# A change to a kernel

A Trainium2 kernel in raw Bass. Each change is traced through the code before it is run; then its result is given, and at the end why.

## The inputs

From the reference program:

~~~python
kernel_name = 'mk_flamingo_gated_d2_seqx_r4_74d05b'
~~~

The reference program's inputs, by name, type and shape:

~~~text
x: float32 [8, 256, 256]
ctx_512: float32 [8, 120, 128]
g_xattn: float32 [2]
g_ffn: float32 [2]
L0_xattn_Wq: float32 [256, 256]
L0_xattn_bq: float32 [256]
L0_xattn_Wk: float32 [128, 256]
L0_xattn_bk: float32 [256]
L0_xattn_Wv: float32 [128, 256]
L0_xattn_bv: float32 [256]
L0_ffn_gate_w: float32 [12, 256]
L0_ffn_expert_bias: float32 [12]
L0_ffn_w1: float32 [8, 512, 256]
L0_ffn_w2: float32 [8, 256, 512]
L1_xattn_Wq: float32 [256, 256]
L1_xattn_bq: float32 [256]
L1_xattn_Wk: float32 [128, 256]
L1_xattn_bk: float32 [256]
L1_xattn_Wv: float32 [128, 256]
L1_xattn_bv: float32 [256]
L1_xattn_Wo: float32 [256, 256]
L1_xattn_bo: float32 [256]
L1_ffn_weight: float32 [256, 256]
L1_ffn_bias: float32 [256]
~~~

## The kernel

This version passes the check below. Parts that the changes do not touch are left out, as marked.

~~~python
import itertools
from contextlib import ExitStack
import concourse.bass as bass
import numpy as np
from concourse import mybir
ALU = mybir.AluOpType
ACT = mybir.ActivationFunctionType
AX = mybir.AxisListType.X
F32, F32R, BF16, F16, I32 = (mybir.dt.float32, mybir.dt.float32r, mybir.dt.bfloat16, mybir.dt.float16,
                             mybir.dt.int32)
P = 128
B, S, D = 8, 256, 256
LK = 120
U = S // P
TILES = B * U
C = D // P
E_ALL, E_FFN, FF = 12, 8, 512
# ... lines 18 to 23 left out
BLOCKS = 2 * TILES + E_FFN - 1
PAIRS = (BLOCKS + 1) // 2
# ... lines 26 to 54 left out
def build(nc, x, ctxT, wq0T, wk0, wv0, bq0, bk0, bv0, gateT, gbias, wmoe, wq1, wk1, wv1, wo1,
          bq1, bk1, bv1, bo1, wfT, bf, gains, c_ident, c_tri, c_count, c_token, c_head, out):
    ctx = ExitStack()
    with ctx:
# ... lines 59 to 64 left out
        bank = [two[i // 2][:, i % 2 * 512:i % 2 * 512 + 512] for i in range(8)]
# ... lines 66 to 77 left out
        slot_i = sb("slot_i", [P, BLOCKS], I32)
        goal_i = sb("goal_i", [P, BLOCKS], I32)
# ... lines 80 to 122 left out
        before = sb("before", [P, E_FFN, E_FFN], F32, con)
# ... lines 124 to 165 left out
        cols_are = sb("cols_are", [P, BLOCKS, 2], F16, rt)
        onerow = sb("onerow", [P, 2, 4, P, 2], F16, rt)
        onecol = sb("onecol", [P, TILES, BLOCKS, 2], F16, rt)
        tokcol = sb("tokcol", [P, TILES, BLOCKS, 2], F16, rt)
        cmp = sb("cmp", [P, BLOCKS + 4, E_FFN - 1], F32, rt)
        blk = sb("blk", [P, BLOCKS + 4], F32, rt)
        blks = sb("blks", [P, 2, PAIRS], F32, rt)
        spare = sb("spare", [P, 2], F32, rt)
        second = sb("second", [P, BLOCKS], F32, rt)
        unused = sb("unused", [P, BLOCKS], F32, rt)
# ... lines 176 to 253 left out
        split_h, split_l, split_d = sems("split_h split_l split_d")
# ... lines 255 to 259 left out
        (x2_ok, st2_ok, var2_ok, rstd2_ok, xn2_ok, xt_done, xt_ok, q_done, q_ok, ql_ok, kp_ok, know_ok, v_ok,
         sel_ok, s_done, max_ok, nmx_ok, nt_done, nmT_ok, st_done, e_ok, pv_done2, vT_ok, w_done, o_ok, ot_done, oT_ok,
         bo_ok, bv_done, wo_done, x3_ok, var3_ok, rstd3_ok, xn3_ok, amax_ok, vT_last, xc3_last, rowmax_ok,
         y_half, act_half, pe_half, dve_half, pool_half) = sems(
# ... lines 264 to 266 left out
            "y_half act_half pe_half dve_half pool_half")
# ... lines 268 to 278 left out
        def live(i, k, n):
            return not isinstance(i, int) or 0 <= 2 * i + k + n < BLOCKS
# ... lines 281 to 317 left out
        def _(sp):
# ... lines 319 to 352 left out
            sp.wait_ge(y_done, BLOCKS)
            sp.dma_start(bf_sb[:], bf.partition_broadcast(3)).then_inc(bf_in, 16)
            for k in range(2):
                sp.wait_ge(y_stored[k], 16 * ((BLOCKS + 1 - k) // 2))
# ... lines 357 to 369 left out
        def _(pool):
# ... lines 371 to 397 left out
            def low(j):
                pool.wait_ge(split_h, j + 1)
# ... lines 400 to 431 left out
            for n in range(BLOCKS):
                if n + AHEAD < BLOCKS:
# ... lines 434 to 457 left out
            pool.wait_ge(y_done, BLOCKS)
# ... lines 459 to 462 left out
            pool.wait_ge(dve_half, 1)
# ... lines 464 to 476 left out
        def _(act):
# ... lines 478 to 523 left out
            def high(j):
# ... lines 525 to 528 left out
                nc.scalar.activation(wh[:, c], wl[:, c].bitcast(F32), ACT.Copy).then_inc(split_h, 1)
# ... lines 530 to 563 left out
            nc.scalar.activation(cols_are[:], count[:, 0:BLOCKS].unsqueeze(2).to_broadcast([P, BLOCKS, 2]), ACT.Copy,
                                 scale=float(P))
# ... lines 566 to 627 left out
            def norm_first_half():
                act.wait_ge(dve_half, 1)
# ... lines 630 to 783 left out
        def _(dve):
            own = Chain(dve, dve_own, dve_tick)
            def norm_stats(b, stat_t, mean_t, less_t, var_t, out_sem):
# ... lines 787 to 794 left out
                dve.tensor_reduce(less_t[:, b, :], mean_t[:, b, :, 0:1], AX, ALU.max, negate=True)
                dve.tensor_reduce(var_t[:, b, :], mean_t[:, b, :, 1:3], AX, ALU.add).then_inc(out_sem, 1)
# ... lines 797 to 807 left out
            def copy_v0(b):
                dve.wait_ge(v0_done, b + 1)
                dve.scalar_tensor_tensor(v0[:, b, 0:D], bank[4][0:LK, 0:D], gain[0:LK, 0:1], bv0g[0:LK, :], ALU.mult,
                                         ALU.add).then_inc(v0_ok, 1)
            def max0_of(b):
                dve.wait_ge(scores_done, b + 1)
                wait(dve, exp_done, b - 1)
                dve.tensor_reduce(negmax[:, b % 2, :], bank[6][:, 0:U * LK].rearrange("p (u k) -> p u k", u=U), AX,
                                  ALU.max, negate=True).then_inc(max_done, 1)
            def add_x1(b):
# ... lines 818 to 821 left out
                for u in range(U):
                    ins = dve.scalar_tensor_tensor(tile_of(b, u), at[:, u, 0:D], rsum[:, u:u + 1], tile_of(b, u), ALU.mult,
                                                   ALU.add)
# ... lines 825 to 832 left out
            def low(j):
                dve.wait_ge(split_h, j + 1)
                c = cols(j, CHUNK)
                dve.tensor_tensor(wl[:, c], wl[:, c].bitcast(F32), wh[:, c], ALU.subtract).then_inc(split_d, 1)
            def logits_of(b):
                dve.wait_ge(logit_done, b + 1)
                dve.tensor_tensor(logit[:, cols(b, U * E_ALL)].rearrange("p (u e) -> p u e", u=U),
                                  bank[5][:, 0:U * GATES].rearrange("p (u e) -> p u e", u=U)[:, :, 0:E_ALL],
                                  gbias_sb[:].rearrange("p (u e) -> p u e", u=U), ALU.add).then_inc(logit_kept, 1)
            dve.wait_ge(set_up, 1)
            def then(ins):
                own.mark(ins)
                own.settle()
# ... lines 846 to 850 left out
            def highest(k, src, i, n):
                then(dve.tensor_reduce(top[:, k, i:n], src[:, i:n], AX, ALU.max))
            def mark_highest(k, src, i, n):
                then(dve.tensor_tensor(eq[:, i:n], src[:, i:n], wide(top[:, k, i:n], E_ALL), ALU.is_equal))
                then(dve.scalar_tensor_tensor(cand[:, i:n], eq[:, i:n], -64.0, over(count[:, 0:E_ALL], n - i), ALU.mult,
                                              ALU.add))
            def keep_first(k, i, n):
                then(dve.tensor_reduce(pick[:, i:n], cand[:, i:n], AX, ALU.min))
                then(dve.tensor_tensor(hot[:, k, i:n], cand[:, i:n], wide(pick[:, i:n], E_ALL), ALU.is_equal))
            def leave(i, n):
                then(dve.scalar_tensor_tensor(left[:, i:n], hot[:, 0, i:n], -3.0e38, lg[:, i:n], ALU.mult, ALU.add))
            for t in range(B + 9):
                if t < B:
                    stats0(t)
                if 0 <= t - 3 < B:
                    copy_bqk(t - 3)
                if t == 3:
                    dve.wait_ge(wv_in, 32)
                    dve.wait_ge(gain_ok, 1)
                    own.mark(dve.tensor_tensor(bv0g[:], bv0_sb[:], gain[:, 0:1].to_broadcast([P, D]), ALU.mult))
                    own.settle()
                    dve.wait_ge(cst_in, IN_CST)
                    dve.tensor_tensor(before[:], over(count[:, 0:E_FFN], E_FFN), wide(count[:, 0:E_FFN], E_FFN),
                                      ALU.is_lt)
                if 0 <= t - 3 < B:
                    copy_v0(t - 3)
                if 0 <= t - 4 < B:
                    max0_of(t - 4)
                if 0 <= t - 8 < B:
                    copy_xT1(t - 8)
                if 0 <= t - 5 < B:
                    add_x1(t - 5)
                if t == 9:
                    dve.wait_ge(gate_in, 32)
                if 0 <= t - 9 < B:
                    logits_of(t - 9)
                if t == B + 6:
                    dve.wait_ge(logit_kept, EARLY // U)
                    highest(0, lg, 0, EARLY)
                    mark_highest(0, lg, 0, EARLY)
                if t == B + 7:
                    keep_first(0, 0, EARLY)
                    leave(0, EARLY)
                    highest(1, left, 0, EARLY)
                if 0 <= t - 5 < B:
                    stats1(t - 5)
                if 0 <= t - 2 < B:
                    copy_kq(t - 2)
                if 0 <= t - VECTOR_FROM < len(VECTOR_LOW):
                    low(VECTOR_LOW[t - VECTOR_FROM])
            dve.memset(pairs[:, TILES, :], 0.0)
            dve.wait_ge(logit_kept, B)
            highest(0, lg, EARLY, TILES)
            mark_highest(0, lg, EARLY, TILES)
            keep_first(0, EARLY, TILES)
            leave(EARLY, TILES)
            highest(1, left, EARLY, TILES)
            dve.tensor_tensor(dif[:], top[:, 1, :], top[:, 0, :], ALU.subtract).then_inc(dif_ok, 1)
            mark_highest(1, left, 0, TILES)
            keep_first(1, 0, TILES)
            dve.tensor_tensor(pairs[:, 0:TILES], hot[:, 0, :, 0:E_FFN], hot[:, 1, :, 0:E_FFN], ALU.add).then_inc(pairs_ok, 1)
            then(dve.tensor_reduce(valid[:].rearrange("p k t -> p (k t)"),
                                   hot[:].rearrange("p k t e -> p (k t) e")[:, :, 0:E_FFN], AX, ALU.add))
            dve.tensor_scalar(prod[:, :, :, E_FFN], valid[:], -1.0, -float(FAR), ALU.add, ALU.mult)
            dve.wait_ge(wf_in, 16)
            dve.tensor_reduce(red[:, 1:2], wf_sb[:], AX, ALU.max, apply_absolute_value=True).then_inc(red_ok, 1)
            for k in range(2):
                dve.wait_ge(xn_stored[k], 16 * (B // 2))
            dve.wait_ge(rank_done, 1)
            ranks = bank[2][:, 0:P].rearrange("p (t e) -> p t e", e=E_FFN)
            then(dve.tensor_scalar(rows_up[:], bank[2][:, P:P + E_FFN], HALF_BLOCK, BLOCK_UP, ALU.add, ALU.add))
            then(dve.scalar_tensor_tensor(ahead[:], over(rows_up[:], E_FFN), -BLOCK_UP, before[:], ALU.add, ALU.mult))
            then(dve.tensor_reduce(first[:], ahead[:], AX, ALU.add))
            then(dve.tensor_tensor(place[:], over(first[:], TILES), ranks, ALU.add))
            then(dve.tensor_tensor(prod[:, :, :, 0:E_FFN], hot[:, :, :, 0:E_FFN],
                                   place[:].unsqueeze(1).to_broadcast([P, 2, TILES, E_FFN]), ALU.mult))
            then(dve.tensor_reduce(pos[:], prod[:].rearrange("p k t e -> p (k t) e"), AX, ALU.add))
            then(dve.tensor_scalar(up[:], pos[:], -HALF_BLOCK, BLOCK_UP, ALU.add, ALU.add))
            dve.tensor_scalar(col[:].rearrange("p t k -> p (t k)"), up[:], -BLOCK_UP, None, ALU.add)
            then(dve.scalar_tensor_tensor(row[:].rearrange("p t k -> p (t k)"), up[:], -BLOCK_UP, pos[:], ALU.add,
                                          ALU.subtract))
            def by_two(ap, n, m):
                return ap.unsqueeze(2).to_broadcast([P, n, m, 2])
            dve.wait_ge(iota_ok, 1)
            then(dve.tensor_tensor(onecol[:], cols_are[:].unsqueeze(1).to_broadcast([P, TILES, BLOCKS, 2]),
                                   by_two(col[:], TILES, BLOCKS), ALU.is_equal))
            then(dve.tensor_tensor(tokcol[:], onecol[:], by_two(token16[:], TILES, BLOCKS), ALU.mult))
            for n in range(4):
                wait(dve, onerow_used, n - 1)
                dve.tensor_tensor(onerow[:, n % 2], rows_are[:].unsqueeze(1).to_broadcast([P, 4, P, 2]),
                                  by_two(row[:, 4 * n:4 * n + 4], 4, P), ALU.is_equal).then_inc(onerow_ok, 1)
# ... lines 942 to 954 stand in the diff
                                               ALU.mult, ALU.add)
# ... lines 956 to 961 stand in the diff
            dve.wait_ge(red_done, 1)
            own.mark(dve.tensor_reduce(red[:, 3:4], bank[4][:, 0:P], AX, ALU.max))
            def weights():
                dve.wait_ge(ex_ok, 1)
                then(dve.tensor_scalar(dif[:], ex[:], 1.0, None, ALU.add))
                then(dve.reciprocal(wgt[:, 0, :], dif[:]))
                then(dve.tensor_tensor(wgt[:, 1, :], wgt[:, 0, :], ex[:], ALU.mult))
                then(dve.tensor_tensor(wval[:], wgt[:], valid[:], ALU.mult))
                then(dve.tensor_scalar(cw[:], wval[:].rearrange("p k t -> p (k t)"), gain[:, 1:2], 0.5, ALU.mult, ALU.mult))
                then(dve.tensor_tensor(wgt[:], wgt[:], wval[:], ALU.subtract))
                then(dve.tensor_tensor(cz[:], wgt[:, 0, :], wgt[:, 1, :], ALU.add))
                then(dve.tensor_scalar(cz[:], cz[:], gain[:, 1:2], None, ALU.mult))
            def scale_of_wf():
                own.settle()
                then(dve.tensor_scalar(red[:, 3:4], red[:, 3:4], 1e-12, None, ALU.max))
                then(dve.reciprocal(red[:, 5:6], red[:, 3:4]))
                then(dve.tensor_scalar(red[:, 7:8], red[:, 5:6], FP8_MAX, FP8_MAX, ALU.mult, ALU.min))
                then(dve.reciprocal(red[:, 9:10], red[:, 7:8]))
            def xl_of(i, k):
                wait(dve, xh_ok, 2 * i + k + 1)
                dve.tensor_tensor(xl[:, k, :], bank[k][:, 0:D], xh[:, k, :], ALU.subtract).then_inc(xl_ok, 1)
            def gate_of(i, k):
                wait(dve, th_ok, 2 * i + k + 1)
                wait(dve, g_done, 2 * i + k - 1)
                dve.scalar_tensor_tensor(gate[:, k, :], th[:], 1.0, bank[2 + k][:], ALU.add, ALU.mult).then_inc(gate_ok, 1)
            def gl_of(i, k):
                wait(dve, gh_ok, 2 * i + k + 1)
                dve.tensor_tensor(gl[:, k, :], bank[4 + k][:], gh[:, k, :], ALU.subtract).then_inc(gl_ok, 1)
            def slot(i, k):
                if live(i, k, 4):
                    xl_of(*ahead_of(i, k, 4))
                if live(i, k, 3):
                    gate_of(*ahead_of(i, k, 3))
                if live(i, k, 2):
                    gl_of(*ahead_of(i, k, 2))
            def pair(i):
                slot(i, 0)
                slot(i, 1)
            def pair_xz(i):
                for k in range(2):
                    slot(i, k)
                    if k == 0:
                        wait_apart(dve, xz_in, 16 * i, dve_tick)
                    t = 2 * i + (k - 2)
                    ins = dve.scalar_tensor_tensor(x_sb[:, cols(t, D)], xz[:, k * D:(k + 1) * D], cz[:, cols(t, 1)],
                                                   x_sb[:, cols(t, D)], ALU.mult, ALU.add)
                ins.then_inc(xz_used, 1)
            slot(-2, 0)
            scale_of_wf()
            slot(-2, 1)
            weights()
            pair(-1)
            pair(0)
            with dve.Fori(1, B + 1) as i:
                pair_xz(i)
            with dve.Fori(B + 1, PAIRS - 3) as i:
                pair(i)
            for i in range(PAIRS - 3, PAIRS):
                pair(i)
            def combine(b, u):
                t = cols(2 * b + u, D)
                if (b, u) == (0, 0):
                    dve.wait_ge(y_half, 16)
                else:
                    dve.wait_ge(y_here[b % 2], 16 * (b // 2 + 1))
                for k in range(2):
                    ins = dve.scalar_tensor_tensor(x_sb[:, t], yg[:, b % 2, k, u, :],
                                                   cw[:, cols((2 * b + u) + k * TILES, 1)], x_sb[:, t], ALU.mult, ALU.add)
                    if k == 0:
                        then(ins)
                ins.then_inc(x2_ok, 1)
            def stats2(b, u):
                dve.wait_ge(x2_ok, 2 * b + u + 1)
                dve.bn_stats(stat2[:, u, :], x_sb[:, cols(2 * b + u, D)]).then_inc(st2_ok, 1)
            def spread(stat_t, mean_t, var_t, less_t, out_sem):
                for u in range(U):
                    ins = dve.bn_aggr(mean_t[:, u, :], stat_t[:, u, :])
                then(ins)
                dve.tensor_scalar(less_t, mean_t[:, :, 0], -1.0, None, ALU.mult)
                dve.tensor_scalar(var_t, mean_t[:, :, 1], EPS, None, ALU.add).then_inc(out_sem, 1)
# ... lines 1042 to 1045 left out
            def spread_half(u, out_sem):
# ... lines 1047 to 1049 left out
                dve.tensor_scalar(var2[:, 0, u:u + 1], mean2[:, 0, u, 1:2], EPS, None, ALU.add).then_inc(out_sem, 1)
            def low_q_half(u, n, q_sem, out_sem):
                dve.wait_ge(q_sem, n)
                for m in range(C):
                    ins = dve.scalar_tensor_tensor(ql[:, 0, m, rows(u)], bank[u][:, m * S + u * P:m * S + u * P + P],
                                                   bq1_sb[:, m:m + 1], qh[:, 0, m, rows(u)], ALU.add, ALU.subtract)
                ins.then_inc(out_sem, 1)
            def low_q(b):
                dve.wait_ge(q_ok, b + 1)
                for m in range(C):
                    ins = dve.scalar_tensor_tensor(ql[:, b % 2, m, :], bank[1][:, m * S:(m + 1) * S], bq1_sb[:, m:m + 1],
                                                   qh[:, b % 2, m, :], ALU.add, ALU.subtract)
                ins.then_inc(ql_ok, 1)
            def maxima(b, u, p):
                dve.wait_ge(s_done, 2 * b + u + 1)
                src = ring(ring_of_scores(b, u) + p)[:].rearrange("p (j n) -> p j n", j=2)[:, :, 0:HG * LK]
                dve.tensor_reduce(nm[:, u, 2 * HG * p:2 * HG * (p + 1)].rearrange("p (j h) -> p j h", j=2),
                                  src.rearrange("p j (h k) -> p j h k", k=LK), AX, ALU.max, negate=True).then_inc(max_ok, 1)
# ... lines 1068 to 1081 left out
            def add_attention(b):
# ... lines 1083 to 1085 left out
                dve.scalar_tensor_tensor(x_sb[:, t], projected(b), gain[:, 2:3], x_sb[:, t], ALU.mult,
                                         ALU.add).then_inc(x3_ok, 1)
            def add_last():
                dve.wait_ge(xn2_ok, B)
                dve.wait_ge(xn3_ok, B - 2)
                for u in range(U):
                    t = cols(2 * (B - 1) + u, D)
                    dve.wait_ge(wo_done, B + u)
                    dve.scalar_tensor_tensor(x_sb[:, t], last_rows(u), gain[:, 2:3], x_sb[:, t], ALU.mult,
                                             ALU.add).then_inc(x3_ok, 1)
# ... lines 1096 to 1106 left out
            def largest_of(b):
                dve.wait_ge(xn3_ok, b + 1)
                dve.tensor_reduce(amx[:, b:b + 1], xn_sb[:, cols(b, U * D)], AX, ALU.max,
                                  apply_absolute_value=True).then_inc(amax_ok, 1)
            def quantise_wf():
# ... lines 1112 to 1114 left out
                then(dve.scalar_tensor_tensor(wf_sb[:], wfe[:].bitcast(F32), LEAST, wf_sb[:], ALU.max, ALU.add))
# ... lines 1116 to 1119 left out
            dve.wait_ge(y_done, BLOCKS)
# ... lines 1121 to 1130 left out
            then(dve.tensor_reduce(own_col[:], heads, AX, ALU.add))
            then(dve.tensor_reduce(own_head[:], own_col[:].rearrange("p j i -> p i j"), AX, ALU.add))
# ... lines 1133 to 1137 left out
            def largest_of_last():
                for u in range(U):
                    dve.wait_ge(xc3_last, u + 1)
                    ins = dve.tensor_reduce(rowmax[:, u:u + 1], xn_sb[:, cols(2 * (B - 1) + u, D)], AX, ALU.max,
# ... lines 1142 to 1153 left out
            spread_half(0, dve_half)
# ... lines 1155 to 1159 left out
            low_q_half(0, 4, act_half, dve_half)
# ... lines 1161 to 1206 left out
            dve.tensor_reduce(red[:, 0:1], amx[:], AX, ALU.max, apply_absolute_value=True).then_inc(red_ok, 1)
            dve.wait_ge(red_done, 2)
            then(dve.tensor_reduce(red[:, 2:3], bank[0][:, 0:P], AX, ALU.max))
# ... lines 1210 to 1216 left out
            def push(b):
                dve.wait_ge(yf_ok, b + 1)
                wait(dve, y8_done, b - 1)
                dve.scalar_tensor_tensor(yt[:, b % 2, :], xn_sb[:, cols(b, U * D)], red[:, 6:7], ym[:, b % 4, :], ALU.mult,
                                         ALU.add).then_inc(yt_ok, 1)
            def add_ffn(b):
                dve.wait_ge(zf_ok, b + 1)
                wait(dve, stored[b % 4], 16 * (b // 4))
                dve.scalar_tensor_tensor(of[:, b % 4, :], zf[:, b % 2, :], gain[:, 3:4], x_sb[:, cols(b, U * D)],
                                         ALU.mult, ALU.add).then_inc(of_ok, 1)
# ... lines 1227 to 1256 left out
        def _(pe):
# ... lines 1258 to 1303 left out
                                        skip_group_check=True)
                ins.then_inc(scores_done, 1)
            def transpose_prob(b):
                pe.wait_ge(exp_done, b + 1)
                wait(pe, probT_copied, b)
                for u in range(U):
                    ins = pe.transpose(bank[0][0:LK, u * P:(u + 1) * P], prob[:, b % 2, u * LK:(u + 1) * LK], ident[:])
                ins.then_inc(probT_done, 1)
            def attend(b):
                pe.wait_ge(probT_copied, b + 1)
                pe.wait_ge(v0_ok, b + 1)
                wait(pe, x1_done, b)
                for u in range(U):
                    ins = pe.matmul(two[1][:, u * 512:u * 512 + D + 1], probT[:, u * P:(u + 1) * P], v0[:, b, :],
                                    start=True, stop=True)
                ins.then_inc(pv_done, 1)
            def transpose_x1(b):
                pe.wait_ge(xq1_ready, b + 1)
                wait(pe, xT1_copied, b)
                pe.wait_ge(v0_ok, min(b + 6, B))
                transposes(bank[4], xq1[:, b % 2, :]).then_inc(xT1_done, 1)
            def gate_of(b):
                pe.wait_ge(xT1_copied, b + 1)
                wait(pe, logit_kept, b)
                if b == 0:
                    pe.wait_ge(kt_ok, B)
                for u in range(U):
                    for c in range(C):
                        ins = pe.matmul(bank[5][:, u * GATES:(u + 1) * GATES], xT1[:, b % 2, c * S + u * P:c * S + u * P + P],
                                        gate_sb[:, c, :], start=(c == 0), stop=(c == C - 1))
                ins.then_inc(logit_done, 1)
            def products1(lo, hi):
                for n, (what, m, h) in list(enumerate(P1))[lo:hi]:
                    wait(pe, p1_act, n - 3)
                    if what == "kt1":
                        ins = pe.matmul(p1_bank(n)[:, 0:HB], wk1_sb[:, m * P:(m + 1) * P], ctxT_sb[:, h * HB:(h + 1) * HB],
                                        start=True, stop=True)
                    else:
                        ins = pe.matmul(p1_bank(n)[0:LK, 0:D], ctxT_sb[:, m * LK:(m + 1) * LK], wv1_sb[:], start=True,
                                        stop=True)
                    ins.then_inc(p1_mm, 1)
            for t in range(B + 9):
                if 0 <= t - 5 < B:
                    attend(t - 5)
                if t == 9:
                    pe.wait_ge(gate_in, 32)
                if t == B + 5:
                    pe.wait_ge(con_in, IN_CON)
                    products1(0, 1)
                if t == B + 7:
                    products1(2, 3)
                if 0 <= t - 9 < B:
                    gate_of(t - 9)
                if t == 2:
                    pe.wait_ge(cst_in, IN_CST)
                    pe.wait_ge(set_up, 1)
                if 0 <= t - 2 < B:
                    transpose_x0(t - 2)
                if t == 2:
                    pe.wait_ge(wq_in, 32)
                if 0 <= t - 2 < B:
                    keys_by_query(t - 2)
                if 0 <= t - 4 < B:
                    transpose_prob(t - 4)
                if t == 2:
                    pe.wait_ge(wv_in, 32)
                if 0 <= t - 2 < B:
                    values0(t - 2)
                if t < B:
                    keys0(t)
                if 0 <= t - 3 < B:
                    scores0(t - 3)
                if t == B + 6:
                    products1(1, 2)
                if 0 <= t - 7 < B:
                    transpose_x1(t - 7)
            def busy(dst, n):
                for _ in range(n):
                    pe.matmul(dst, wh[:, 0:P], wh[:, 0:CHUNK], start=True, stop=True, skip_group_check=True)
            def whole(c, n, b):
# ... lines 1384 to 1389 stand in the diff
            for n in range(1, TILES + 1):
                ins = pe.matmul(bank[2][:, n * E_FFN:W], tri[:, P:2 * P], pm[:, 0:W - n * E_FFN], start=False,
                                stop=n == TILES, skip_group_check=True)
# ... lines 1393 to 1400 stand in the diff
                    ins = pe.matmul(bank[3][:, 0:BLOCKS], onerow[:, n % 2, m // 2, :, m % 2],
                                    tokcol[:, 4 * n + m // 2, :, m % 2], start=(n == m == 0), stop=(n == 3 and m == 7))
                ins.then_inc(onerow_used if n < 3 else slots_done, 1)
                if n < 3:
                    busy(bank[5], 1)
            def experts(i):
                e = pe.value_load(blk_i[0:1, cols(i, 1)], min_val=0, max_val=E_FFN ** 4 - 1)
# ... lines 1408 to 1417 stand in the diff
                wait(pe, y_kept, 2 * i + k - 1)
            def y_part(k, e, n):
                c, part = n // 3, n % 3
                a = slice(c * P, (c + 1) * P)
                ins = pe.matmul(bank[6 + k][:, 0:D], (gl if part == 2 else gh)[:, k, a],
                                (wl if part == 1 else wh)[:, bass.ds(e + (C * FF + c * D), D)], start=n == 0,
                                stop=n == 3 * FC - 1)
                if n == 3 * FC - 1:
                    ins.then_inc(y_done, 1)
            def wait_h(i, k):
                wait(pe, xl_ok, 2 * i + k + 1)
                wait(pe, gate_ok, 2 * i + k - 1)
            def h_part(k, e, n):
                c, part = n // 3, n % 3
                ins = pe.matmul(bank[2 + k][:], (xl if part == 2 else xh)[:, k, c * P:(c + 1) * P],
                                (wl if part == 1 else wh)[:, bass.ds(e + c * FF, FF)], start=n == 0, stop=n == 3 * C - 1)
                if n == 3 * C - 1:
                    ins.then_inc(h_done, 1)
            def wait_x(i, k):
                wait(pe, gathered[k], 16 * (i + 1))
                wait(pe, xl_ok, 2 * i + k - 1)
            def x_part(k, c):
                ins = pe.transpose(bank[k][:, c * P:(c + 1) * P], xg[:, k, c * P:(c + 1) * P], ident[:])
                if c == C - 1:
                    ins.then_inc(xgT_done, 1)
            def wait_g(i, k):
                wait(pe, gate_ok, 2 * i + k + 1)
                wait(pe, gl_ok, 2 * i + k - 1)
            def g_part(k, c):
                ins = pe.transpose(bank[4 + k][:, c * P:(c + 1) * P], gate[:, k, c * P:(c + 1) * P], ident[:])
                if c == FC - 1:
                    ins.then_inc(g_done, 1)
            def mix(i, k, e_y, e_h):
                y, h, x, g = live(i, k, 0), live(i, k, 3), live(i, k, 4), live(i, k, 2)
                (hi, hk), (xi, xk), (gi, gk) = ahead_of(i, k, 3), ahead_of(i, k, 4), ahead_of(i, k, 2)
                if x:
                    wait_x(xi, xk)
                    for c in range(C):
                        x_part(xk, c)
                if h:
                    wait_h(hi, hk)
                for n in range(3 * C):
                    if h:
                        h_part(hk, e_h, n)
                    if y:
                        if n == 0:
                            wait_y(i, k)
                        y_part(k, e_y, 2 * n)
                        y_part(k, e_y, 2 * n + 1)
                if g:
                    wait_g(gi, gk)
                    for c in range(FC):
                        g_part(gk, c)
            def pair(i):
                e = experts(i)
                for k in range(2):
                    mix(i, k, e[k], e[2 + k])
# ... lines 1475 to 1480 stand in the diff
            for i in range(PAIRS - 3, PAIRS):
                pair(i)
            def transpose_x(b):
                pe.wait_ge(xn2_ok, b + 1)
                wait(pe, vT_ok, 2 * (b - 1))
                for c in range(C):
                    for u in range(U):
                        ins = pe.transpose(bank[0][:, c * S + u * P:c * S + u * P + P],
                                           xq2[:, b % 2, u, c * P:(c + 1) * P], ident[:])
                ins.then_inc(xt_done, 1)
            def transpose_half(u, n, xn_sem, out_sem):
                pe.wait_ge(xn_sem, n)
                for c in range(C):
                    ins = pe.transpose(bank[u][:, c * S + u * P:c * S + u * P + P], xq2[:, 0, u, c * P:(c + 1) * P], ident[:])
                ins.then_inc(out_sem, 1)
            def queries_half(u, n, xT_sem, out_sem):
                pe.wait_ge(xT_sem, n)
                for m in range(C):
                    for c in range(C):
                        ins = pe.matmul(bank[u][:, m * S + u * P:m * S + u * P + P], wq1_sb[:, c, m * P:(m + 1) * P],
                                        xT2[:, c, rows(u)], start=(c == 0), stop=(c == C - 1))
                ins.then_inc(out_sem, 1)
            def unread(n, width, at=2):
                for _ in range(n):
                    pe.matmul(bank[at][:, 0:width], wq1_sb[:, 0, 0:P], wq1_sb[:].rearrange("p c n -> p (c n)")[:, 0:width],
                              start=True, stop=True)
            def transpose_max(b):
                pe.wait_ge(nmx_ok, b + 1)
                wait(pe, oT_ok, min(b, B - 2))
                for u in range(U):
                    ins = pe.transpose(bank[0][:, u * P:(u + 1) * P], nmx[:, u, :], ident[:])
                ins.then_inc(nt_done, 1)
            def queries(b, m):
                pe.wait_ge(xt_ok, b + 1)
                wait(pe, o_ok, 2 * (b - 1))
                for c in range(C):
                    ins = pe.matmul(bank[1][:, m * S:(m + 1) * S], wq1_sb[:, c, m * P:(m + 1) * P], xT2[:, c, :],
                                    start=(c == 0), stop=(c == C - 1))
                if m == C - 1:
                    ins.then_inc(q_done, 1)
            def scores(b, u):
                if (b, u) == (0, 0):
                    pe.wait_ge(dve_half, 2)
                else:
                    pe.wait_ge(ql_ok, b + 1)
                pe.wait_ge(know_ok, b + 1)
                n = ring_of_scores(b, u)
                ring_free(pe, n)
                ring_free(pe, n + 1)
                for c in range(C):
                    for i, (q, part) in enumerate(((qh, 0), (qh, 1), (ql, 0))):
                        for j in range(NB):
                            g = slice(32 * j, 32 * j + 32)
                            at = j % 2 * 512 + c * 2 * LK
                            ins = pe.matmul(ring(n + j // 2)[:, at:at + 2 * LK], q[g, b % 2, c, u * P:(u + 1) * P],
                                            know[g, b % 2, part * C + c].rearrange("p k n -> p (k n)"),
                                            start=(i == 0), stop=(i == 2), skip_group_check=True)
                ins.then_inc(s_done, 1)
            def products_by_key(b, r, k, i, tiles):
                for j in range(2 * tiles.start, 2 * tiles.stop):
                    g = slice(32 * j, 32 * j + 32)
                    at = j % 2 * 512 + k * S
                    w, a = ((know[g, b % 2, r, k, :], qh[g, b % 2, r, :]),
                            (know[g, b % 2, C + r, k, :], qh[g, b % 2, r, :]),
                            (know[g, b % 2, r, k, :], ql[g, b % 2, r, :]),
                            (sel[g, 2 * r + k, :], nmT[g, :]))[i]
                    ins = pe.matmul(ring(ring_of_keys(b, r) + j // 2)[0:LK, at:at + S], w, a, start=(i == 0 and k == 0),
                                    stop=(i == 3), skip_group_check=True)
                return ins
            def scores_by_key(b, r, tiles=BOTH):
                pe.wait_ge(ql_ok, b + 1)
                pe.wait_ge(know_ok, b + 1)
                for n in range(tiles.start, tiles.stop):
                    ring_free(pe, ring_of_keys(b, r) + n)
                for k in range(2):
                    for i in range(3):
                        products_by_key(b, r, k, i, tiles)
            def less_maxima(b, r, tiles=BOTH):
                pe.wait_ge(nmT_ok, b + 1)
                for k in range(2):
                    ins = products_by_key(b, r, k, 3, tiles)
                ins.then_inc(st_done, 1)
            def values(b, r, p):
                pe.wait_ge(e_ok, 4 * b + 2 * r + p + 1)
                pe.wait_ge(v_ok, b + 1)
                if b == B - 1:
                    pe.wait_ge(e_ok, 4 * b + 2)
                elif r == 0:
                    pe.wait_ge(ql_ok, b + 2)
                else:
                    wait(pe, x3_ok, b)
                for j in range(NB):
                    ins = pe.matmul(valued(b, r)[32 * j:32 * j + 32, p * S:(p + 1) * S],
                                    vnow[:, b % 3, 8 * r + 4 * p + j, :], pT[:, r, p, j * S:(j + 1) * S], start=True,
                                    stop=True, skip_group_check=True)
                ins.then_inc(pv_done2, 1)
            def transpose_values(b, r):
                if b < B - 1:
                    pe.wait_ge(vT_ok, 2 * b + r + 1)
                elif r == 0:
                    pe.wait_ge(vT_last, 1)
                else:
                    pe.wait_ge(vT_ok, 2 * (B - 1) + 1)
                if r == 1 and b < B - 2:
                    pe.wait_ge(o_ok, 2 * b + 1)
                for u in range(U):
                    for p in range(2):
                        ins = pe.transpose(turned(b, r)[:, (2 * u + p) * P:(2 * u + p + 1) * P],
                                           vT[:, r, p * S + u * P:p * S + u * P + P], ident[:])
                ins.then_inc(w_done, 1)
            def transpose_o(b, r):
                pe.wait_ge(o_ok, 2 * b + r + 1)
                if b < B - 2:
                    pe.wait_ge(xt_ok, b + 3)
                elif b == B - 1:
                    pe.wait_ge(e_ok, 4 * b + 3)
                for u in range(U):
                    ins = pe.transpose(outputs(b, r)[:, r * S + u * P:r * S + u * P + P], att_o[:, r, u, :], ident[:])
                ins.then_inc(ot_done, 1)
            def start_projection(b):
                pe.matmul(projected(b), one2[:], bo2[:].unsqueeze(1).to_broadcast([2, U, D]), start=True, stop=False,
                          skip_group_check=True)
            def project_half(b, u, c, last):
                ins = pe.matmul(projected(b)[:, u * D:(u + 1) * D], oT[:, c, u * P:(u + 1) * P], wo1_sb[:, c, :],
                                start=False, stop=last, skip_group_check=True)
                if last:
                    ins.then_inc(wo_done, 1)
            def project(b, u):
                if u == 0:
                    pe.wait_ge(oT_ok, b + 1)
                    if b < B - 2:
                        pe.wait_ge(nmT_ok, b + 2)
                    start_projection(b)
                for c in range(C):
                    project_half(b, u, c, u == U - 1 and c == C - 1)
            pe.wait_ge(l1_in, 16 * 4)
            pe.wait_ge(y_kept, BLOCKS)
            for c in range(C):
# ... lines 1619 to 1629 stand in the diff
            transpose_half(1, 1, xn2_ok, xt_done)
            unread(1, D)
            queries_half(1, 1, xt_ok, q_done)
            pe.wait_ge(sel_ok, 1)
            pe.wait_ge(one2_ok, 1)
            pe.wait_ge(bo_ok, 1)
            scores(0, 0)
            unread(2, D, 0)
            for t in range(1, B):
                if 0 <= t - 2:
                    values(t - 2, 1, 0)
                    values(t - 2, 1, 1)
                    transpose_values(t - 2, 0)
                scores(t - 1, 1)
                transpose_x(t)
                if 0 <= t - 2:
                    transpose_values(t - 2, 1)
                    transpose_o(t - 2, 0)
                scores_by_key(t - 1, 0)
                if 0 <= t - 2:
                    transpose_o(t - 2, 1)
                queries(t, 0)
                transpose_max(t - 1)
                queries(t, 1)
                less_maxima(t - 1, 0)
                if 0 <= t - 2:
                    project(t - 2, 0)
                scores_by_key(t - 1, 1)
                less_maxima(t - 1, 1)
                if 0 <= t - 2:
                    project(t - 2, 1)
                values(t - 1, 0, 0)
                scores(t, 0)
                values(t - 1, 0, 1)
            values(B - 2, 1, 0)
            values(B - 2, 1, 1)
            transpose_values(B - 2, 0)
            scores(B - 1, 1)
            transpose_values(B - 2, 1)
            scores_by_key(B - 1, 0)
            transpose_o(B - 2, 0)
            transpose_o(B - 2, 1)
            unread(1, D, 0)
            pe.wait_ge(oT_ok, B - 1)
            start_projection(B - 2)
            transpose_max(B - 1)
            for c in range(C):
                project_half(B - 2, 0, c, False)
            less_maxima(B - 1, 0)
            project_half(B - 2, 1, 0, False)
            scores_by_key(B - 1, 1, FIRST)
            less_maxima(B - 1, 1, FIRST)
            project_half(B - 2, 1, 1, True)
            scores_by_key(B - 1, 1, SECOND)
            less_maxima(B - 1, 1, SECOND)
            for r in range(C):
                for p in range(2):
                    values(B - 1, r, p)
            transpose_values(B - 1, 0)
            transpose_values(B - 1, 1)
            transpose_o(B - 1, 0)
            pe.wait_ge(x3_ok, B - 1)
            for u in range(U):
                pe.matmul(last_rows(u), one2[:], bo2[:], start=True, stop=False, skip_group_check=True)
            transpose_o(B - 1, 1)
            for r in range(C):
                pe.wait_ge(oT_ok, B + r)
                for u in range(U):
                    ins = pe.matmul(last_rows(u), oT[:, r, u * P:(u + 1) * P], wo1_sb[:, r, :], start=False, stop=r == C - 1,
                                    skip_group_check=True)
                    if r == C - 1:
                        ins.then_inc(wo_done, 1)
            unread(7, D)
            whole(0, 2, 0)
            pe.wait_ge(wf8_ok, 1)
            unread(7, D)
            def turn(b):
                pe.wait_ge(yt_ok, b + 1)
                wait(pe, y8T_ok, b - 1)
                for c in range(C):
# ... lines 1710 to 1787 left out
~~~

## The check

Each version is built for the chip and then run in the instruction-level simulator with its race detector on. The run must end, and the outputs must be finite and agree with the reference within bounds. A version can fail by a data race, a semaphore race, a deadlock, NaN or inf, wrong values, a read of memory that it has not written, or a refusal by the build. The simulator fills memory that was never written with NaN and refuses most reads of bytes that still belong to an earlier tile.

## Change 1, to the kernel above

~~~diff
--- before.py
+++ after.py
@@ -942,13 +942,10 @@
             dve.tensor_scalar(spare[:], token[:, 0:2], 2.0 * TILES * P + 1.0, None, ALU.add)
             then(dve.scalar_tensor_tensor(cmp[:], over(first[:, 1:E_FFN], BLOCKS + 4), 1.0 / P,
                                           wide(count[:, 0:BLOCKS + 4], E_FFN - 1), ALU.mult, ALU.is_le))
+            then(dve.tensor_reduce(blk[:], cmp[:], AX, ALU.add))
             dve.wait_ge(slots_done, 1)
             dve.tensor_reduce(slot_i[:], bank[3][:, 0:BLOCKS].unsqueeze(2), AX, ALU.max,
                               apply_absolute_value=True).then_inc(slots_kept, 1)
-            dve.tensor_scalar(second[:], bank[3][:, 0:BLOCKS], 0.0, float(TILES * P), ALU.is_lt, ALU.mult)
-            for k in range(2):
-                dve.tensor_scalar(unused[:, k::2], bank[3][:, k:BLOCKS:2], 0.0, spare[:, k:k + 1], ALU.is_equal, ALU.mult)
-            then(dve.tensor_reduce(blk[:], cmp[:], AX, ALU.add))
             for k, n in enumerate((1, 3, 4)):
                 ins = dve.scalar_tensor_tensor(blk_i[:] if k == 2 else blks[:, k, :], blk[:, n:n + BLOCKS:2],
                                                float(E_FFN ** (k + 1)), blks[:, k - 1, :] if k else blk[:, 0:BLOCKS:2],
@@ -956,6 +953,11 @@
                 if k < 2:
                     then(ins)
             ins.then_inc(blocks_kept, 1)
+            dve.tensor_scalar(second[:], bank[3][:, 0:BLOCKS], 0.0, float(TILES * P), ALU.is_lt, ALU.mult)
+            for k in range(2):
+                ins = dve.tensor_scalar(unused[:, k::2], bank[3][:, k:BLOCKS:2], 0.0, spare[:, k:k + 1], ALU.is_equal,
+                                        ALU.mult)
+            then(ins)
             then(dve.tensor_tensor(second[:], second[:], unused[:], ALU.add))
             dve.wait_ge(slots_kept, 1)
             dve.tensor_tensor(goal_i[:], slot_i[:], second[:], ALU.add).then_inc(goals_kept, 1)
@@ -1384,6 +1386,8 @@
                 pe.wait_ge(red_ok, n)
                 pe.transpose(bank[b][:, 0:P], red[:, c:c + 1].to_broadcast([P, P]), ident[:]).then_inc(red_done, 1)
             products1(3, 8)
+            pe.wait_ge(split_h, 1)
+            busy(bank[5], 6)
             pe.wait_ge(pairs_ok, 1)
             pm, W = pairs[:].rearrange("p t e -> p (t e)"), P + E_FFN
             pe.matmul(bank[2][:, 0:W], tri[:, 0:P], pm, start=True, stop=False, skip_group_check=True)
@@ -1393,8 +1397,7 @@
             ins.then_inc(rank_done, 1)
             whole(1, 1, 4)
             products1(8, len(P1))
-            pe.wait_ge(split_h, 1)
-            busy(bank[5], 7)
+            busy(bank[5], 13)
             for n in range(4):
                 pe.wait_ge(onerow_ok, n + 1)
                 for m in range(8):
@@ -1408,10 +1411,12 @@
                 return [e // E_FFN ** k % E_FFN * WE for k in range(4)]
             pe.wait_ge(split_l, CHUNKS - len(VECTOR_LOW))
             pe.wait_ge(split_d, len(VECTOR_LOW))
-            busy(bank[5], 5)
+            busy(bank[5], 8)
             pe.wait_ge(blocks_kept, 1)
-            e0, e1 = experts(0), experts(1)
+            e0 = experts(0)
             busy(bank[5], 3)
+            e1 = experts(1)
+            busy(bank[5], 6)
             pe.wait_ge(p1_act, len(P1))
             def wait_y(i, k):
                 wait(pe, gl_ok, 2 * i + k + 1)
@@ -1475,6 +1480,7 @@
             mix(-2, 0, None, None)
             for s, e in ((-3, e0[0]), (-2, e0[1]), (-1, e1[0])):
                 mix(s // 2, s % 2, None, e)
+                busy(bank[7], 2)
             pair(0)
             with pe.Fori(1, PAIRS - 3) as i:
                 pair(i)
@@ -1619,11 +1625,11 @@
                 ins = pe.matmul(bank[1][0:2, 0:D], bv1_sb[:, c:c + 1].to_broadcast([P, 2]), wo1_sb[:, c, :], start=c == 0,
                                 stop=c == C - 1)
             ins.then_inc(bv_done, 1)
-            unread(4, C * D)
+            unread(5, C * D)
             pe.wait_ge(y_half, 16)
+            unread(3, C * D)
+            pe.wait_ge(dve_half, 1)
             unread(2, C * D)
-            pe.wait_ge(dve_half, 1)
-            unread(1, C * D)
             transpose_half(0, 2, act_half, pe_half)
             unread(1, D)
             queries_half(0, 3, act_half, pe_half)
~~~

### Trace

1. Hunks in order.
 - DVE, blocks: the `blk` reduction moves ahead of `slots_done`. `second` and `unused` (readers of `bank[3]`) move after the `blocks_kept` increment, with a `then(ins)`.
 - PE, before `pairs_ok`: `pe.wait_ge(split_h, 1)` and `busy(bank[5], 6)` are added after `products1(3, 8)`.
 - PE, after `products1(8, len(P1))`: the `split_h` wait goes and busy rises from 7 to 13 on `bank[5]`.
 - PE, experts: busy 5 becomes 8. `experts(0)` and `experts(1)` are split by 3 busy matmuls, with 6 after.
 - PE, warm-up mixes: `busy(bank[7], 2)` follows each of the three.
 - PE, tail: `unread` counts change from 4/2/1 to 5/3/2, on `bank[2]`.

2. DVE data flow. `cmp` is written under `then`, so the moved `blk` reduction reads settled data, and it is itself under `then` before the k=0 instruction reads `blk`. With n = 1, 3, 4, the k=0 and k=1 results are each settled. k=2 writes `blk_i` and increments `blocks_kept`. `spare` was issued before two settled instructions. BLOCKS = 2*16+7 = 39, so `unused[:, 0::2]` has 20 columns and `unused[:, 1::2]` has 19, matching `bank[3][:, k:39:2]`. `then(ins)` covers the later of two disjoint writes, after `second`, and the addition follows. Names and operands are unchanged, and each instruction has at most one PSUM tensor.

3. `blocks_kept` used to follow the reads of `bank[3]`; now it precedes three of them. Can PE overwrite `bank[3]` early? After `blocks_kept`, busy writes only `bank[5]`. `mix(-2, 0)` has only x live (2i+k+4 = 0) and writes `bank[0]`. The mix for s=-3 is h block 0, in `bank[2]`. The mix for s=-2 is h block 1, in `bank[3]`, and `wait_h(0, 1)` needs `xl_ok >= 2`. The increments of `xl_ok` come from `xl_of`, issued by DVE in `slot(-2, 0)` and `slot(-2, 1)`. Before those, DVE has passed `then(ins)` after the `unused` reads. `xl_ok` therefore orders the bank's reuse.

4. `bank[2]` for h block 0: DVE's `ranks` and `rows_up` reads are settled well before `xl_ok >= 1`. `bank[4]` is read for `red[:, 3:4]`; `scale_of_wf` settles it before `slot(-2, 1)`, and the transposes of g block 0 require a later `gate_ok`. Both are ordered.

5. Could the moved `split_h` wait deadlock? PE now needs it before producing the ranks. DVE's `low(...)` in its main loop waits `split_h` at j+1 >= 1 before ever reaching `pairs_ok`, and PE already waited for `pairs_ok` before the ranks. So the first `split_h` increment cannot depend on the ranks in a kernel that ends. No new cycle appears. The same wait covers the first chunk of `wh`, which busy reads.

6. What does the new `busy(bank[5], 6)` overwrite? The last user of `bank[5]` is `gate_of(7)` at t=16 (B+8, the final trip). It waits `logit_kept >= 7`, writes the logits and increments `logit_done` to 8. DVE's `logits_of(7)` waits `logit_done >= 8`, reads `bank[5][:, 0:U * GATES]` and increments `logit_kept` to 8. Which PE wait needs that eighth increment before busy writes with `start=True`?

7. PE's path from `gate_of(7)` to busy: at t=16 no transpose, attend or product follows. Then comes `products1(3, 8)`, whose waits are `p1_act` up to 7-3 = 4. Then comes `split_h >= 1`. Neither names `logit_kept`. `p1_act >= 4` says that product 3 was evacuated. Its evacuation is in the ACT lines left out; nothing printed ties it to the logits. `split_h` is incremented by ACT's `high`, whose printed instruction reads only `wl`. In the old order, `pairs_ok` stood between: DVE waits `logit_kept >= B` itself and then increments `pairs_ok`, so PE's busy followed the read. The new busy precedes `pe.wait_ge(pairs_ok, 1)`.

8. Is the overlap real in memory? `busy` writes `bank[5]` on all partitions, starting at column 0, so it covers the logit columns. The Trainium skill's PSUM page says a TensorE write and a VectorE read on one bank and quadrant at once raise a collision. Elapsed time of products 3 to 7 is no order. The unseen ACT evacuation code could carry an indirect order, for instance after `dif_ok`; that remains the open point.

9. The other busy calls. The 13 on `bank[5]` follow `pairs_ok` and `rank_done` issue, so the DVE logits read is past. The 8, 3 and 6 sit where busy already stood or after it. `p1_act` is waited after them as before, and `bank[5]` already took busy before that wait. `experts` reads `blk_i` after `blocks_kept` in both calls.

10. `busy(bank[7], 2)`: y is dead for s=-3..-1 (`live(i, k, 0)` is negative), so no partial sum stands in `bank[7]`. The first is y block 1, with `start=n == 0`, later on PE. Product evacuations ended with `p1_act` at `len(P1)`, and the h and x waits add DVE and ACT progress. Nothing printed reads that bank then.

11. Tail: the `unread` calls write `bank[2]`, already written by an `unread` before `y_half` under the same earlier waits. The next users start after `dve_half`. `y_half` and `dve_half` are still waited before `transpose_half`. Closed.

12. Weighing: `bank[3]`, the expert loads, `bank[7]` and the tail are ordered. The one place where a protecting wait was jumped is `busy(bank[5], 6)` ahead of `pairs_ok`, against DVE's read in `logits_of(7)`. On the printed lines nothing orders them, so the forecast is a race in PSUM, subject to the unseen ACT order of `p1_act`.

Verdict before the run: it fails with a data race (chance of passing: 36 in 100).

### Result

The version failed with a data race.

~~~text
PsumBankConflict: PSUM bank conflict (core 0): PE WRITE(two2) and the earlier DVE READ(two2) both use PSUM bank 5, partitions 0-31, and nothing orders them: the earlier instruction is DVE instruction #181 and engine PE is only synchronized with DVE instructions through #176.
Prior Instruction I-1857 : DVE TensorTensor wait:S[logit_done]>=8 out=[dt.float32@logit_set+168:[[192, 128], [1, 24]]] in=[dt.float32@two2_set+512:[[1024, 128], [32, 2], [1, 12]], dt.float32@gbias_sb_set:[[24, 128], [1, 24]]] op=AluOpType.add  update:S[logit_kept]++1
Current Instruction I-3147 :  PE Matmult wait:S[split_h]>=1 out=[dt.float32@two2_set+512:[[1024, 128], [1, 512]]] in=[dt.float32r@wh_set:[[16384, 128], [1, 512]], dt.float32r@wh_set:[[16384, 128], [1, 128]]] start_tensor_calc=True stop_tensor_calc=True tile_size=(128, 128) tile_position=(0, 0) 
~~~

## Trying a fix

Steps 7 and 12 found it: DVE #181 is `logits_of(7)`, with `logit_done>=8`, while PE's `split_h>=1` matmul starts `busy(bank[5], 6)`, synchronized only through #176. A repair can supply `logit_kept` at `B` there; waiting keeps the early busy run.

~~~diff
--- before.py
+++ after.py
@@ -1388,4 +1388,5 @@
             products1(3, 8)
             pe.wait_ge(split_h, 1)
+            pe.wait_ge(logit_kept, B)
             busy(bank[5], 6)
             pe.wait_ge(pairs_ok, 1)
~~~

The eighth `logit_kept` increment completes with the read in `logits_of(7)`, so every new write to `bank[5]` follows it. That read needs `logit_done` at 8, which PE has already issued, and DVE comes to it before it needs ranks, so no cycle appears. The remaining risk is a hidden fault in the left-out evacuation of the products or around `busy(bank[7], 2)`; the printed waits make both unlikely. Chance of passing: 88 in 100.

The patched version passed the check.

The run confirms that `pe.wait_ge(logit_kept, B)` suffices with every other line of the change in place; the patched version was not run on a chip. It cures the fault with the one wait that was missing. It gives up any overlap of the six early busy matmuls with the last logits read. Moving them behind `pairs_ok` would order them too, but takes back that part of the change. No hunk was tested alone.

## Why change 1 failed

Under the check's rule, a PE write and a DVE read of one PSUM bank on the same partitions need an order between them. Before the change, `pairs_ok` gave it: DVE raises that semaphore only after its own `dve.wait_ge(logit_kept, B)`. The Trainium skill's PSUM page says that the colliding read mostly gets wrong data. On a chip. The logits could therefore be read wrong when the two overlap, and a write landing before the read would replace the logits. Not run.

The trace in hindsight. The forecast was right, and by the real cause. Steps 6 to 8 decided it. One clause is false: step 3 says that after `blocks_kept` busy writes only `bank[5]`, but the added `busy(bank[7], 2)` calls also come after that wait. Steps 1 and 10 count them, and the forecast does not rest on the clause. Step 8 left open whether unseen ACT lines order the pair; the message settles that they do not. Step 5 rested on the values of `VECTOR_FROM` and `VECTOR_LOW`, and step 10 partly on the left-out product evacuations. The patched version passed with all the busy calls, the `blk` move and the `bank[7]` writes in place, which settles those doubts for the simulator only.

To carry over. When throwaway matmuls are added or moved ahead of a wait, find the last accesses to their PSUM bank by other engines and a PE wait that follows their completion, directly or through a chain of other waits, as `pairs_ok` did here. A wait that no such chain ties to those accesses does not protect the bank, and neither does elapsed time.
